# A change to a kernel

A Trainium2 kernel in raw Bass. Each change is traced through the code before it is run; then its result is given, and at the end why.

## The inputs

From the reference program:

~~~python
kernel_name = 'mk_xattn_seq_d4_seqx_r8_5ddc14'
~~~

The reference program's inputs, by name, type and shape:

~~~text
x: float32 [4, 256, 256]
ctx_2048: float32 [4, 256, 256]
mask_BxS2_bf1: bool [4, 256]
mask_BxS2_ik0: int32 [4, 256]
mask_Bx1xSxS2_ff0: float32 [4, 1, 256, 256]
L0_xattn_ln1_scale: float32 [256]
L0_xattn_ln1_offset: float32 [256]
L0_xattn_wq1: float32 [256, 2048]
L0_xattn_bq1: float32 [2048]
L0_xattn_wk1: float32 [256, 2048]
L0_xattn_bk1: float32 [2048]
L0_xattn_wv1: float32 [256, 2048]
L0_xattn_bv1: float32 [2048]
L0_xattn_wo1: float32 [2048, 256]
L0_xattn_bo1: float32 [256]
L0_xattn_bias_k1: float32 [1, 1, 16, 128]
L0_xattn_bias_v1: float32 [1, 1, 16, 128]
L0_xattn_ln2_scale: float32 [256]
L0_xattn_ln2_offset: float32 [256]
L0_xattn_wq2: float32 [256, 2048]
L0_xattn_bq2: float32 [2048]
L0_xattn_wk2: float32 [256, 2048]
L0_xattn_bk2: float32 [2048]
L0_xattn_wv2: float32 [256, 2048]
L0_xattn_bv2: float32 [2048]
L0_xattn_wo2: float32 [2048, 256]
L0_xattn_bo2: float32 [256]
L0_xattn_bias_k2: float32 [1, 1, 16, 128]
L0_xattn_bias_v2: float32 [1, 1, 16, 128]
L0_xattn_ln_mlp_scale: float32 [256]
L0_xattn_ln_mlp_offset: float32 [256]
L0_xattn_w_fc1: float32 [256, 1024]
L0_xattn_b_fc1: float32 [1024]
L0_xattn_w_fc2: float32 [1024, 256]
L0_xattn_b_fc2: float32 [256]
L1_xattn_ln1_w: float32 [256]
L1_xattn_ln1_b: float32 [256]
L1_xattn_q_w: float32 [256, 256]
L1_xattn_q_b: float32 [256]
L1_xattn_k_w: float32 [256, 256]
L1_xattn_k_b: float32 [256]
L1_xattn_v_w: float32 [256, 256]
L1_xattn_v_b: float32 [256]
L1_xattn_cproj_w: float32 [256, 256]
L1_xattn_cproj_b: float32 [256]
L1_xattn_ln2_w: float32 [256]
L1_xattn_ln2_b: float32 [256]
L1_xattn_fc_w: float32 [256, 1024]
L1_xattn_fc_b: float32 [1024]
L1_xattn_proj_w: float32 [1024, 256]
L1_xattn_proj_b: float32 [256]
L2_xattn_q_w: float32 [256, 256]
L2_xattn_q_b: float32 [256]
L2_xattn_kv_w: float32 [256, 512]
L2_xattn_kv_b: float32 [512]
L2_xattn_out_w: float32 [256, 256]
L2_xattn_out_b: float32 [256]
L2_xattn_postnorm_w: float32 [256]
L2_xattn_mlp_w1: float32 [256, 1024]
L2_xattn_mlp_b1: float32 [1024]
L2_xattn_mlp_w2: float32 [1024, 256]
L2_xattn_mlp_b2: float32 [256]
L3_xattn_Wq: float32 [256, 256]
L3_xattn_bq: float32 [256]
L3_xattn_Wk: float32 [256, 64]
L3_xattn_bk: float32 [64]
L3_xattn_Wv: float32 [256, 64]
L3_xattn_bv: float32 [64]
L3_xattn_Wo: float32 [256, 256]
L3_xattn_bo: float32 [256]
L3_xattn_gamma: float32 [256]
L3_xattn_beta: float32 [256]
~~~

## The kernel

This version passes the check below. Parts that the changes do not touch are left out, as marked.

~~~python
import math
from contextlib import ExitStack
import concourse.bass as bass
from concourse import mybir
F32 = mybir.dt.float32
F32R = mybir.dt.float32r
BF16 = mybir.dt.bfloat16
ALU = mybir.AluOpType
ACT = mybir.ActivationFunctionType
AX = mybir.AxisListType
NB = 4
TOK = 256
# ... lines 13 to 30 left out
def f32(ap):
    return ap.bitcast(F32)
# ... lines 33 to 55 left out
NROW = len(ROWS)
# ... lines 57 to 83 left out
def mm3(pe, o, wh, wl, xh, xl, first, last, skip=False):
    pe.matmul(o, wh, xh, start=first, stop=False, skip_group_check=skip)
    pe.matmul(o, wh, xl, start=False, stop=False, skip_group_check=skip)
    return pe.matmul(o, wl, xh, start=False, stop=last, skip_group_check=skip)
def ln_stats(dve, w, S, tag, k, src, scr, rms=False):
# ... lines 89 to 99 left out
def ln_rsqrt(pool, w, S, tag, k, scr, eps, neghalf, rms=False):
# ... lines 101 to 109 left out
def ln_norm(dve, w, S, tag, k, src, scr, rms=False):
# ... lines 111 to 167 left out
        self.S = Sems(nc, top)
# ... lines 169 to 191 left out
    S, r, p = c.S, k % 4, PIECES[k]
# ... lines 193 to 210 left out
    S, w = c.S, c.act_w
# ... lines 212 to 227 left out
    S, w = c.S, c.dve_w
# ... lines 229 to 236 left out
    S, w = c.S, c.pool_w
# ... lines 238 to 265 left out
NORMS = {0: [(2, "stats")], 1: [(2, "norm")], 3: [(2, "turn"), (2, "scale"), (3, "stats")],
         4: [(2, "parts"), (3, "norm")], 5: [(3, "turn"), (3, "scale")], 6: [(3, "parts")]}
def mlp_turn(c, s, b):
    S, w = c.S, c.pe_w
# ... lines 270 to 280 left out
    S, dve, w, m, scr = c.S, c.dve, c.dve_w, s.m, s.scr(c, b)
# ... lines 282 to 301 left out
def mlp_sp(c, s, prev, nxt):
    sp, w, S = c.sp, c.sp_w, c.S
    before_end(c, w, prev)
    sp.dma_start(s.b2[:], c.dram["rows"][s.row]).then_inc(S["ld_b2"], 16)
# ... lines 306 to 314 left out
    S, pe, w, m = c.S, c.pe, c.pe_w, s.m
# ... lines 316 to 333 left out
    S, act, w, m = c.S, c.act, c.act_w, s.m
# ... lines 335 to 342 left out
    S, dve, w, I = c.S, c.dve, c.dve_w, 16 * s.m + i
# ... lines 344 to 346 left out
def mlp_pe(c, s, prev, nxt):
    S, pe, w, m = c.S, c.pe, c.pe_w, s.m
# ... lines 349 to 372 left out
    for i in range(17):
# ... lines 374 to 380 left out
        for b, x in NORMS.get(i, ()):
            if x == "turn":
# ... lines 383 to 390 left out
    S, act, w, m = c.S, c.act, c.act_w, s.m
# ... lines 392 to 407 left out
    S, dve, w, m = c.S, c.dve, c.dve_w, s.m
# ... lines 409 to 435 left out
    S, pool, w, m = c.S, c.pool, c.pool_w, s.m
# ... lines 437 to 466 left out
    S = c.S
# ... lines 468 to 478 left out
AHEAD = {114: [(0, "stats")], 115: [(0, "norm")], 116: [(0, "turn"), (0, "scale")], 118: [(0, "parts")],
         119: [(1, "stats")], 120: [(1, "norm")], 121: [(1, "turn"), (1, "scale")], 127: [(1, "parts")]}
# ... lines 481 to 499 left out
def attn_sp(c, s):
    S, sp, w, dram = c.S, c.sp, c.sp_w, c.dram
# ... lines 502 to 520 left out
    sp.dma_start(s.bo[:], dram["rows"][ROWS["bo0"]]).then_inc(S["ld_bo"], 16)
    for t in range(NI + 4):
# ... lines 523 to 530 left out
        if t == 48:
            w.wait_ge(S["pool_xb"], 4)
            sp.dma_start(s.bo[:], dram["rows"][ROWS["bo1"]]).then_inc(S["ld_bo"], 16)
def attn_pe(c, s, nxt):
    S, pe, w = c.S, c.pe, c.pe_w
# ... lines 536 to 621 left out
    for t in range(NI + 4):
# ... lines 623 to 640 left out
        for b, x in AHEAD.get(t, ()):
            if x == "turn":
# ... lines 643 to 646 left out
    S, act, w = c.S, c.act, c.act_w
# ... lines 648 to 716 left out
def attn_dve(c, s, nxt):
    S, dve, w = c.S, c.dve, c.dve_w
# ... lines 719 to 758 left out
    def values_less(m):
        vb = s.VB[:].rearrange("p (a b) -> p a b", a=2)
        w.wait_ge(S["pe_v"], m + 1)
        w.wait_ge(S["pool_u"], m + 1)
        dve.tensor_tensor(vb, vb, s.U[:, m % 3, 0].unsqueeze(1).broadcast_to([128, 2, 256]), ALU.add
# ... lines 764 to 828 left out
            if k not in ON_POOL:
                piece_dve(c, k)
        if t == NI + 3:
            mlp_low(c, nxt, 0)
        if t >= 4 and (t - 4) % 16 == 15:
            residual((t - 4) // 16)
        if 3 <= t < NI + 3:
            heads_out(t - 3)
        if 2 <= t < NI + 2:
            probs(t - 2)
        if t // 16 < 7:
            n = t // 16 + 1
            if t % 16 == 7:
                stats(n)
            if t % 16 == 8:
                norm(n)
            if t % 16 == 10:
                scaled(n)
            if t % 16 == 11:
                tokens_low(n)
        if t == 62:
            key_biases(1)
        for b, x in AHEAD.get(t, ()):
            mlp_ahead_dve(c, nxt, b, x)
def attn_pool(c, s, nxt):
    S, pool, w = c.S, c.pool, c.pool_w
    def rsqrt(n):
        ln_rsqrt(pool, w, S, "ln", n, s.scr, 1e-5, c.neghalf)
    def out_bias(n):
        b = n % 4
        w.wait_ge(S["ln_xn"], n + 1)
        w.wait_ge(S["ld_bo"], 16 * (n // 4 + 1))
        for t in range(2):
            m = pool.tensor_tensor(c.X[:, 2 * b + t, :], c.X[:, 2 * b + t, :], s.bo[:], ALU.add)
        m.then_inc(S["pool_xb"])
    def key_column(i):
        a, b, h = dec(i)
        w.wait_ge(S["pe_s"], i - 1)
        w.wait_ge(S["dve_bk"], a + 1)
        pool.tensor_copy(s.KT[:, i % 2, :, 256:258], f32(s.BK[:, h])).then_inc(S["pool_kcol"])
    def value_rows(m):
        w.wait_ge(S[f"ld_u{m % 3}"], 16 * (m // 3 + 1))
        pool.tensor_tensor(s.U[:, m % 3, 0], s.U[:, m % 3, 0], s.U[:, m % 3, 1], ALU.subtract).then_inc(S["pool_u"])
    def probs(i):
        r = i % 4
        w.wait_ge(S["dve_rl"], i + 1)
        for t in range(2):
            m = pool.tensor_scalar(s.E[:, i % 3, t, 0:256], s.E[:, i % 3, t, 0:256], s.rl[:, r, t:t + 1], None,
                                   ALU.mult)
        m.then_inc(S["pool_p"])
    rsqrt(0)
    key_column(0)
    value_rows(0)
    out_bias(0)
    for t in range(NI + 4):
        if t + 1 < NI:
            key_column(t + 1)
        for place in range(2):
            for k in pieces_at(t, place):
                if k in ON_POOL:
                    piece_pool(c, k)
        if t < NI:
            probs(t)
        if t % 2 == 0 and t // 2 + 1 < NI // 2:
            value_rows(t // 2 + 1)
        if t // 16 < 7:
            if t % 16 == 7:
                rsqrt(t // 16 + 1)
            if t % 16 == 11:
                out_bias(t // 16 + 1)
        for b, x in AHEAD.get(t, ()):
            if x == "stats":
                mlp_rsqrt(c, nxt, b)
def attn_end(c, w):
    S = c.S
    w.wait_ge(S["pe_w"], NI)
    w.wait_ge(S["act_split"], 92)
    w.wait_ge(S["act_ot"], NI)
    split_done(S, w, 92)
    w.wait_ge(S["dve_x"], 8)
# ... lines 909 to 917 stand in the diff
               "pv": (16, 16, 32), "os": (16, 16, 32), "g": (16, 32, 32)}
IN_MLP = {1: {0: ["mask"], 4: ["maskrow"], 6: ["k0", "k1", "kh", "kl"], 7: ["v0", "v1", "va", "k_out", "mask_out"],
              8: ["stats"], 9: ["norm"], 10: ["turn", "scale"], 11: ["th", "tl", "res"], 12: ["q0", "q1", "qh", "ql"],
              13: ["q_out", "stats+"], 14: ["norm+"]},
          2: {0: ["mask"], 4: ["maskrow"], 6: ["k0", "k1", "kh", "kl"], 7: ["v0", "v1", "va", "k_out", "mask_out"],
              9: ["turn", "th", "tl", "res"], 10: ["q0", "q1", "qh", "ql"], 11: ["q_out", "x0", "x1", "xh", "xl"],
              12: ["x_out", "v2", "v3", "vb"]},
          3: {3: ["mask"], 6: ["k0", "kh", "kl"], 7: ["v0", "v1", "va", "k_out"], 8: ["maskparts"],
              9: ["turn", "th", "tl", "res"], 10: ["q0", "q1", "qh", "ql"], 11: ["q_out"]}}
# ... lines 927 to 944 stand in the diff
                  8: [(1, "stats")], 10: [(1, "norm")], 12: [(1, "turn"), (1, "scale")], 14: [(1, "parts")]},
              2: {2: [(0, "stats")], 5: [(0, "norm")], 8: [(0, "turn"), (0, "scale")], 11: [(0, "parts")],
                  14: [(1, "stats")], 17: [(1, "norm")], 20: [(1, "turn"), (1, "scale")], 23: [(1, "parts")]}}
PIECES_AT = {1: {}, 2: {1: 96, 4: 97, 7: 98, 10: 99}, 3: {}}
class Heads:
    def __init__(self, c, l, sl, n_x, Y, above):
        self.above = above
        self.l, self.W, self.n_x, self.Y = l, c.W[sl], n_x, Y
        self.nh, self.d, self.nkv = nh, d, nkv = {1: (16, 16, 16), 2: (16, 16, 16), 3: (32, 8, 8)}[l]
        self.nkt = nkt = 4 if l == 2 else 2
        self.NK = 128 * nkt
        self.units = nkt // 2
        self.G, self.L = GROUP[l], LAG[l]
        self.NR, self.NV = RING[l]
        self.P, self.KP = nh // 2, nkv if l == 3 else nkv // 2
        self.N = NB * self.P
        self.WD = WIDTH[l]
        self.TB = 2 * self.P * self.units // self.WD
        self.T = NB * self.TB
        self.four = 4 * self.units // self.WD
        self.R = 3 * d + (0 if l == 3 else 1)
        self.rep, self.rp = nh // nkv, 2 if l == 3 else 1
        self.nm_t = 2 if l != 3 else 1
        self.ch = 16 + {1: 2, 2: 5, 3: 8}[l]
        self.o = {n: sum(k[:l - 1]) for n, k in TILE_COUNTS.items()}
        self.SB, self.STB, self.OB, self.MB, self.RB, self.PB = c.B[1:3], c.B[3:5], c.B[0], c.B[5], c.B[6], c.B[7]
        self.n_po = 2 * (nh // 16)
        self.qh, self.ql, self.kh, self.kl = (c.stage[:, n, :].bitcast(F32R).rearrange("p (a b) -> p a b", a=2)
                                              for n in range(4))
        self.Q, self.K, self.V = {}, {}, {}
    def take_batch(self, j):
        self.main = self.main if self.Q else self.c_tiles()
        sb = self.main
        if j < self.NR:
            self.Q[j] = sb("Q", [128, self.P, 256], F32R)
            self.K[j] = sb("K", [128, self.KP, self.NK], F32R)
        self.V[j] = sb("V", [128, self.nkt, self.nkv, 32])
    def take_first(self, c):
        self.c_tiles = c.tiles
        self.rest = sb = c.tiles()
        self.take_batch(0)
        if self.l == 3:
            self.M3, self.MT = sb("M3", [128, 2, 2, 256]), sb("MT", [128, 2, 2, 256])
            self.MTh, self.MTl = sb("MTh", [128, 2, 512], F32R), sb("MTl", [128, 2, 512], F32R)
        else:
            self.mask = c.dram[f"mask{self.l}"]
            self.mraw = sb("mraw", [128, 2, 256], self.mask.dtype, self.above)
            self.mrow = sb("mrow", [128, 2, self.NK], F32R, self.above)
        if self.l == 2:
            self.xh, self.xl = sb("xh", [128, 2, 256], F32R), sb("xl", [128, 2, 256], F32R)
        self.vb, self.ob = sb("vb", [128, 256], F32, self.above), sb("ob", [128, 256], F32, self.above)
        self.qbs = sb("qbs", [128, 2], F32, self.above)
    def take_rest(self, c):
        for j in range(1, max(self.NR, self.NV)):
            self.take_batch(j)
        sb = self.main
        self.NPT = KEPT[self.l]
        self.PT = [sb("PT", [128, self.nkt, 256]) for _ in range(self.NPT)]
        self.nm = sb("nm", [128, 4, self.G, 2])
        self.np = sb("np", [128, 2, 2, 2, self.G // 2, 2], F32R)
        self.rows = sb("rows", [128, 2, 128], F32R)
        if self.l == 3:
            self.Em = sb("Em", [128, 4, 256], BF16)
        if self.l == 3:
            self.identR = sb("identR", [128, 128], F32R)
        sb = self.rest
        self.OS = sb("OS", [128, 2, self.nh // 4, 256])
        self.On = sb("On", [128, 2, 256])
        self.rl = sb("rl", [128, 2, self.nh], F32, self.above)
        self.OTh, self.OTl = sb("OTh", [128, 2, 256], F32R), sb("OTl", [128, 2, 256], F32R)
        if self.l == 3:
            self.gam, self.bet = sb("gam", [128, 256]), sb("bet", [128, 256])
            self.Yo = sb("Yo", [128, 2, 2, 256])
    def x_bank(self, b):
        return self.MB if b else self.PB
    def all(self, n):
        return TILE_COUNTS[n][self.l - 1]
    def chosen(self, b, steps):
        steps = [(b + (x[-1] == "+") - (x[-1] == "-"), x.rstrip("+-")) for x in steps]
        return [(b, x) for b, x in steps if b < NB]
    def during(self, i):
# ... lines 1026 to 1033 left out
    def posts_at(self, n):
        b, k = divmod(n - self.L - sum(MEET[self.l]) + 1, self.TB)
        if self.l == 3 and b == 3 and k in POSTS_LAST:
            return 3, POSTS_LAST[k]
        return (b - 1, POSTS[self.l].get(k, ())) if 0 < b < NB else (0, ())
# ... lines 1039 to 1056 left out
    def turns_at(self, n):
        g, r = divmod(n - TURN[self.l] + 1, self.G * self.units // self.WD)
# ... lines 1059 to 1067 left out
    S = c.S
# ... lines 1069 to 1093 left out
def prep_bank_free(s, w, S, b, x):
# ... lines 1095 to 1097 left out
        before = order[order.index(x) - 1]
    elif b:
        before, k, b = HELD[l][min(b - 1, 1)][-1], k - 1, b - 1
# ... lines 1101 to 1107 left out
    elif before == "v":
        w.wait_ge(S["v0"], k + 1)
    elif before == "w":
        w.wait_ge(S["v1"], b + 1)
# ... lines 1112 to 1115 left out
def heads_prep_sp(c, s, b, x):
    S, sp, w, dram, l = c.S, c.sp, c.sp_w, c.dram, s.l
# ... lines 1118 to 1123 left out
    def spread(P, rows, dst, n, sem):
        for y in range(2):
            at = slice(64 * y + n, 64 * y + n + 3 * d - 2, 3)
            src = P[64 * y:64 * y + 64] if rows == 128 else P[0:64, 0, :]
            sp.dma_start(f32(dst[at]), f32(src)).then_inc(S[sem], 16)
    if x == "mask" and l == 3:
# ... lines 1130 to 1134 left out
    elif x == "mask":
        if b >= 2:
            w.wait_ge(S["mask_row"], s.pk(b) - 1)
        sp.dma_start(s.mraw[:, j, :], s.mask[b]).then_inc(S[f"ld_mask{j}"], 16)
        if b == 0:
            sp.dma_start(s.vb[:], dram["rows"][ROWS[f"vb{l}"]]).then_inc(S["ld_vb"], 16)
            sp.dma_start(s.ob[:], dram["rows"][ROWS[f"ob{l}"]]).then_inc(S["ld_ob"], 16)
    if x == "mask" and l == 3 and b == 0:
        sp.dma_start(s.vb[:], dram["rows"][ROWS[f"vb{l}"]]).then_inc(S["ld_vb"], 16)
        sp.dma_start(s.ob[:], dram["rows"][ROWS[f"ob{l}"]]).then_inc(S["ld_ob"], 16)
    elif x == "mask_out":
# ... lines 1146 to 1150 left out
    elif x == "q_out":
        slot_free("q")
        w.wait_ge(S["hq"], s.pk(b) + 1)
        spread(s.qh, 128, s.Q[r], 0, "dma_hq")
        spread(s.qh, 128, s.Q[r], 1, "dma_hq")
        w.wait_ge(S["lq"], s.pk(b) + 1)
        spread(s.ql, 128, s.Q[r], 2, "dma_lq")
    elif x == "k_out":
        slot_free("k")
        rows, K = 64 if l == 3 else 128, s.K[r][:, :, 0:256]
        w.wait_ge(S["hk"], s.pk(b) + 1)
        spread(s.kh, rows, K, 0, "dma_hk")
        spread(s.kh, rows, K, 2, "dma_hk")
        w.wait_ge(S["lk"], s.pk(b) + 1)
        spread(s.kl, rows, K, 1, "dma_lk")
    elif x == "x_out":
        slot_free("k")
        K = s.K[r][:, :, 256:512]
        w.wait_ge(S["hx"], b + 1)
        spread(s.xh, 128, K, 0, "dma_hx")
        spread(s.xh, 128, K, 2, "dma_hx")
        w.wait_ge(S["lx"], b + 1)
        spread(s.xl, 128, K, 1, "dma_lx")
def heads_prep_pe(c, s, b, x):
    S, pe, w, l, W, ps = c.S, c.pe, c.pe_w, s.l, s.W, s.PB
# ... lines 1176 to 1195 left out
    if x == "turn":
# ... lines 1197 to 1203 left out
    elif x in ("q0", "q1"):
# ... lines 1205 to 1208 left out
        if x == "q1":
            z.then_inc(S["pq"])
    elif x in ("k0", "k1"):
# ... lines 1212 to 1214 left out
        if x == "k1" or l == 3:
            z.then_inc(S["pk"])
    elif x in ("v0", "v1"):
# ... lines 1218 to 1220 left out
        if x == "v1":
            z.then_inc(S["pe_v0"])
    elif x in ("x0", "x1"):
# ... lines 1224 to 1232 left out
        if x == "x1":
            z.then_inc(S["px"])
    elif x in ("v2", "v3"):
# ... lines 1236 to 1238 left out
        if x == "v3":
            z.then_inc(S["pe_v1"])
def heads_prep_act(c, s, b, x):
    S, act, w, l = c.S, c.act, c.act_w, s.l
    hTh = c.hTh[:, :, 0:256]
    def high(name, idx, bias, P, rows, n, ps=s.PB):
# ... lines 1245 to 1247 left out
        for m in range(n):
            z = act.activation(P[0:rows, m, :], ps[0:rows, m * 256:m * 256 + 256], ACT.Identity, bias=bias(m))
# ... lines 1250 to 1258 left out
    if x == "th" and l == 1:
# ... lines 1260 to 1262 left out
    elif x == "th":
# ... lines 1264 to 1266 left out
    elif x == "qh":
        w.wait_ge(S["qbs"], l)
        high("q", s.pk(b), lambda m: s.qbs[:, m:m + 1], s.qh, 128, 2)
    elif x == "kh":
        rows = 64 if l == 3 else 128
        high("k", s.pk(b), lambda m: c.col("kb", l, m)[0:rows], s.kh, rows, s.nm_t)
    elif x == "xh":
        high("x", b, lambda m: c.col("kb", l, m), s.xh, 128, 2, s.x_bank(b))
def heads_prep_dve(c, s, b, x):
    S, dve, w, l, d, nh = c.S, c.dve, c.dve_w, s.l, s.d, s.nh
    j, Xb, hTh, hTl = b % 2, c.X[:, 2 * b:2 * b + 2, :], c.hTh[:, :, 0:256], c.hTl[:, :, 0:256]
    def low(name, idx, bias, H, L, rows, n, ps=s.PB):
        w.wait_ge(S["h" + name], idx + 1)
        w.wait_ge(S["dma_l" + name], 32 * idx)
        for m in range(n):
            z = dve.scalar_tensor_tensor(out=L[0:rows, m, :], in0=ps[0:rows, m * 256:m * 256 + 256], scalar=bias(m),
                                         in1=f32(H[0:rows, m, :]), op0=ALU.add, op1=ALU.subtract)
        z.then_inc(S["l" + name])
    def values(half):
# ... lines 1286 to 1290 left out
        for t in range(2):
            z = dve.tensor_tensor(s.V[r][:, 2 * half + t, :, 0:d],
                                  s.PB[:, t * 256:t * 256 + wd].rearrange("p (h d) -> p h d", d=d),
                                  s.vb[:, 0:wd].rearrange("p (h d) -> p h d", d=d), ALU.add)
# ... lines 1295 to 1315 left out
    elif x == "tl":
# ... lines 1317 to 1319 left out
    elif x == "ql":
        low("q", s.pk(b), lambda m: s.qbs[:, m:m + 1], s.qh, s.ql, 128, 2)
    elif x == "kl":
        rows = 64 if l == 3 else 128
        if b == 0:
            dve.tensor_scalar(s.qbs[:], c.col("qb", l, 0, 2), QSCALE[s.ch], None, ALU.mult).then_inc(S["qbs"])
        low("k", s.pk(b), lambda m: c.col("kb", l, m)[0:rows], s.kh, s.kl, rows, s.nm_t)
    elif x == "xl":
        low("x", b, lambda m: c.col("kb", l, m), s.xh, s.xl, 128, 2, s.x_bank(b))
    elif x == "va":
        w.wait_ge(S["pe_v0"], s.pk(b) + 1)
        values(0)
    elif x == "vb":
        w.wait_ge(S["pe_v1"], b + 1)
        values(1)
def heads_prep_pool(c, s, b, x):
    S, pool, w, l, j = c.S, c.pool, c.pool_w, s.l, b % 2
    if x == "maskrow":
# ... lines 1338 to 1347 left out
    elif x == "res":
# ... lines 1349 to 1356 left out
def heads_post_pe(c, s, b, x):
    S, pe, w, l, W = c.S, c.pe, c.pe_w, s.l, s.W
# ... lines 1359 to 1372 left out
    elif x == "onT":
        w.wait_ge(S["h_on"], s.po(b + 1, 0))
        turn4(pe, s.MB, s.On, c.ident).then_inc(S["h_onT"])
    elif x in ("c0", "c1"):
# ... lines 1377 to 1385 left out
def heads_post_act(c, s, b, x):
    S, w = c.S, c.act_w
    if x == "oth":
# ... lines 1389 to 1391 left out
def heads_post_dve(c, s, b, x):
    S, dve, w, d, nh = c.S, c.dve, c.dve_w, s.d, s.nh
    if x[:2] == "on" and x != "onT":
# ... lines 1395 to 1404 left out
    elif x == "otl":
# ... lines 1406 to 1414 left out
    elif x == "fstats":
# ... lines 1416 to 1418 left out
    elif x == "fnorm":
        ln_norm(dve, w, S, "ln", 24 + b, s.Y[:, 2 * b:2 * b + 2, :], c.scr)
def heads_post_pool(c, s, b, x):
    S, pool, w = c.S, c.pool, c.pool_w
    if x == "fstats":
        ln_rsqrt(pool, w, S, "ln", 24 + b, c.scr, 1e-6, c.neghalf)
    elif x == "fnorm":
# ... lines 1426 to 1435 left out
def close_pe(c, s):
    S, pe, w, W, P = c.S, c.pe, c.pe_w, s.W, s.pk(3)
# ... lines 1438 to 1448 left out
    w.wait_ge(S["v0"], P + 1)
# ... lines 1450 to 1458 left out
        for e in range(2):
            o, k = 512 + e * 256, slice(t * 128, t * 128 + 128)
            z = mm3(pe, s.SB[t][:, 0:256], s.OTh[:, e, k], s.OTl[:, e, k], W[:, o:o + 256], W[:, CH + o:CH + o + 256],
                    e == 0, e == 1)
        z.then_inc(S["h_c"])
def close_act(c, s):
    S, w, P = c.S, c.act_w, s.pk(3)
    w.wait_ge(S["h_c"], P)
    for t in range(2):
        k = slice(t * 128, t * 128 + 128)
        w.wait_ge(S["h_onT"], P + 1 + t)
        c.act.copy(s.OTh[:, :, k], (s.PB, s.RB)[t][:, 0:256].rearrange("p (a b) -> p a b", a=2)).then_inc(S["h_oth"])
def close_dve(c, s):
    S, dve, w, d, P = c.S, c.dve, c.dve_w, s.d, s.pk(3)
    scr = c.scr
    st, mv, rs = scr["st"], scr["mv"], scr["rs"]
    def divided(t):
        v = (s.MB, s.RB)[t][:].rearrange("p (h c) -> p h c", c=32)
        rl = s.rl[:, t, 16:32]
        w.wait_ge(S["h_po"], s.po(3, 2 + t) + 1)
        dve.reciprocal(rl, v[:, :, d]).then_inc(S["h_rl"])
        w.wait_ge(S["h_rl"], s.po(3, 2 + t) + 1)
        dve.tensor_tensor(s.On[:, t, 16 * d:32 * d].rearrange("p (h d) -> p h d", d=d), v[:, :, 0:d],
                          rl.unsqueeze(2).broadcast_to([128, 16, d]), ALU.mult).then_inc(S["h_on"])
    def low(t):
        k = slice(t * 128, t * 128 + 128)
        w.wait_ge(S["h_oth"], P + 1 + t)
        dve.tensor_tensor(s.OTl[:, :, k], (s.PB, s.RB)[t][:, 0:256].rearrange("p (a b) -> p a b", a=2),
                          f32(s.OTh[:, :, k]), ALU.subtract).then_inc(S["h_otl"])
    def moments(t):
        X = s.Y[:, 6 + t, :]
        w.wait_ge(S["h_c"], P + 1 + t)
        w.wait_ge(S["h_xb"], P + 1)
        dve.tensor_tensor(X, s.SB[t][:, 0:256], X, ALU.add).then_inc(S["h_y"])
        w.wait_ge(S["h_y"], P + 1 + t)
        dve.bn_stats(st[:, t, :], X).then_inc(S["ln_stats"])
        w.wait_ge(S["ln_stats"], 28 + t)
        dve.bn_aggr(mv[:, t, :], st[:, t, :]).then_inc(S["ln_moments"])
        w.wait_ge(S["ln_moments"], 28 + t)
    def centred(t):
        w.wait_ge(S["ld_gam"], 16)
        w.wait_ge(S["st_out1"], 16)
        dve.scalar_tensor_tensor(out=s.Yo[:, 1, t, :], in0=s.Y[:, 6 + t, :], scalar=mv[:, t, 0:1], in1=s.gam[:],
                                 op0=ALU.subtract, op1=ALU.mult).then_inc(S["f_centred"])
    def scaled(t):
        w.wait_ge(S["f_centred"], t + 1)
        w.wait_ge(S["ln_rsqrt"], 28 + t)
        w.wait_ge(S["ld_bet"], 16)
        dve.scalar_tensor_tensor(out=s.Yo[:, 1, t, :], in0=s.Yo[:, 1, t, :], scalar=rs[:, 4 + t:5 + t], in1=s.bet[:],
                                 op0=ALU.mult, op1=ALU.add).then_inc(S["f_out"])
    w.wait_ge(S["h_onT"], P)
    for t in range(2):
        divided(t)
    w.wait_ge(S["h_c"], P)
    for t in range(2):
        low(t)
    moments(0)
    centred(0)
    moments(1)
    scaled(0)
    centred(1)
    scaled(1)
def close_pool(c, s):
    S, pool, w = c.S, c.pool, c.pool_w
    mv, rs = c.scr["mv"], c.scr["rs"]
    for t in range(2):
        w.wait_ge(S["ln_moments"], 28 + t)
        pool.tensor_scalar(rs[:, 2 + t:3 + t], mv[:, t, 1:2], 1e-6, None, ALU.add).then_inc(S["ln_eps"])
        w.wait_ge(S["ln_eps"], 28 + t)
        pool.tensor_tensor(rs[:, 4 + t:5 + t], rs[:, 2 + t:3 + t], c.neghalf[:, 0:1], ALU.pow).then_inc(S["ln_rsqrt"])
def close_sp(c, s):
    S, sp, w = c.S, c.sp, c.sp_w
    for t in range(2):
        w.wait_ge(S["f_out"], 4 + t)
        sp.dma_start(c.dram["out"][3][128 * t:128 * t + 128], s.Yo[:, 1, t, :]).then_inc(S["st_out1"], 16)
def heads_sp(c, s):
    S, sp, w, dram, l = c.S, c.sp, c.sp_w, c.dram, s.l
    def maxima_rows(g):
        b, pair, n = g * s.G // s.nh, g * s.G % s.nh // 2, s.G // 2
        w.wait_ge(S["t_rows"], s.o["g"] + g + 1)
# ... lines 1539 to 1545 stand in the diff
        sp.dma_start(s.bet[:], dram["rows"][ROWS["beta"]]).then_inc(S["ld_bet"], 16)
    for n in range(s.steps() + 1):
        for g in s.turns_at(n):
            maxima_rows(g)
        for b, x in s.preps(n - 1):
            heads_prep_sp(c, s, b, x)
        if l == 2 and n == 3 * s.TB + 1:
            spread_done(c, w, 2)
            for k in PIECES_AT[2].values():
                piece_sp(c, k)
        b, steps = s.posts_at(n - 2)
        if "fnorm" in steps:
            w.wait_ge(S["f_out"], b + 1)
            sp.dma_start(dram["out"][b].rearrange("(t p) d -> p t d", p=128), s.Yo[:, b % 2]
                         ).then_inc(S[f"st_out{b % 2}"], 16)
    if l == 3:
        close_sp(c, s)
        w.wait_ge(S["st_out0"], 32)
        w.wait_ge(S["st_out1"], 48)
def heads_pe(c, s, nxt):
    S, pe, w, l = c.S, c.pe, c.pe_w, s.l
    nh, nkt = s.nh, s.nkt
    def ready(b):
        for x in "qk":
            w.wait_ge(S["dma_h" + x], 64 * (s.pk(b) + 1))
            w.wait_ge(S["dma_l" + x], 32 * (s.pk(b) + 1))
        if l == 2:
            w.wait_ge(S["dma_hx"], 64 * (b + 1))
            w.wait_ge(S["dma_lx"], 32 * (b + 1))
        if l != 3:
            w.wait_ge(S[f"dma_mask{b % 2}"], 32 * (2 * (l - 1) + b // 2 + 1))
    def by_query(n):
        p, u, y = s.unit(n)
        q, r = p % s.P, p // s.P % s.NR
        at = slice(64 * y, 64 * y + s.R)
        w.wait_ge(S["t_mx"], s.o["mx"] + (n - 1) * (2 if l == 3 else 1))
        if l == 2:
            pe.matmul(s.SB[y][:], s.Q[r][at, q, u * 128:u * 128 + 128], s.K[r][at, q, :], start=True, stop=True
                      ).then_inc(S["t_s"])
            return
        for e in range(2):
            z = pe.matmul(s.SB[y][:, 256 * e:256 * e + 256], s.Q[r][at, q, 128 * e:128 * e + 128],
                          s.K[r][at, q // s.rp, :], start=True, stop=True)
        z.then_inc(S["t_s"])
    def by_key(n, e):
        p, u, y = s.unit(n)
        q, r, g = p % s.P, p // s.P % s.NR, 2 * p // s.G
        at, o = slice(64 * y, 64 * y + s.R + 2), (2 * u + e) * 128
        w.wait_ge(S[f"dma_rows{g % 2}"], 32 * ((s.o["g"] + g) // 2 + 1))
        w.wait_ge(S["t_ex"], s.o["ex"] + n - 1)
        if n < 2:
            w.wait_ge(S["m_x"], 4 * (l - 1) + 2)
        z = pe.matmul(s.STB[y][:, 256 * e:256 * e + 256], s.K[r][at, q // s.rp, o:o + 128], s.Q[r][at, q, :],
                      start=l != 3 or e == 0, stop=l != 3, skip_group_check=l == 3)
        if l != 3 and e == 1:
            z.then_inc(S["t_st"])
    def add_mask(n):
        b, bank = n // (s.WD * s.TB), s.STB[n % 2]
        w.wait_ge(S["mask_low"], b + 1)
        w.wait_ge(S["ident_r"], 1)
        pe.matmul(bank[:], s.identR[:], s.MTh[:, b % 2, :], start=False, stop=False, skip_group_check=True)
        pe.matmul(bank[:], s.identR[:], s.MTl[:, b % 2, :], start=False, stop=True, skip_group_check=True
                  ).then_inc(S["t_st"])
    def queries(n, y):
        if y == 0 and n < s.T and n % s.TB == 0:
            ready(n // s.TB)
        if y == 0 and n < 2:
            w.wait_ge(S["m_gelu"], 16 * l)
        for k in s.in_step(n)[y:y + 1]:
            by_query(k)
    def keys(n):
        if l == 3:
            for e in range(2):
                for k in s.in_step(n):
                    by_key(k, e)
            for k in s.in_step(n):
                add_mask(k)
        else:
            for k in s.in_step(n):
                by_key(k, 0)
                by_key(k, 1)
    def attend(gi, k):
        b, g = gi // (nh // 4), gi % (nh // 4)
        i0 = 4 * gi
        w.wait_ge(S["v0"], s.pk(b) + 1)
        if l == 2:
            w.wait_ge(S["v1"], b + 1)
# ... lines 1633 to 1664 left out
    for n in range(s.steps()):
# ... lines 1666 to 1682 left out
        for b, x in s.norms(n):
            if x == "turn":
                if b == 0:
                    w.wait_ge(S["v0"] if l == 1 else S["v1"], 4)
# ... lines 1687 to 1689 left out
def heads_act(c, s, nxt):
    S, act, w, l = c.S, c.act, c.act_w, s.l
# ... lines 1692 to 1704 left out
    def maxima_rows(g):
# ... lines 1706 to 1708 left out
        act.copy(s.rows[0:4 * s.G, g % 2, :], s.RB[0:4 * s.G, 0:128]).then_inc(S["t_rows"])
# ... lines 1710 to 1748 left out
    S, dve, w, l = c.S, c.dve, c.dve_w, s.l
# ... lines 1750 to 1787 left out
    S, pool, w, l = c.S, c.pool, c.pool_w, s.l
# ... lines 1789 to 1812 left out
def program(nc, x_in, ctx_in, mask1, mask2, mask3, mask3t, wts, cols_in, rows_in, vrows, ident_in, out):
    dram = {"x": x_in, "ctx": ctx_in, "mask1": mask1, "mask2": mask2, "mask3": mask3, "mask3t": mask3t, "wts": wts,
            "cols": cols_in, "rows": rows_in, "vrows": vrows, "ident": ident_in, "out": out}
    with ExitStack() as top:
        c = Common(nc, top, dram)
        S, sb = c.S, c.tiles()
# ... lines 1819 to 1884 left out
def layouts(i):
    import numpy as np
    A = {n: np.asarray(v) for n, v in i.items()}
# ... lines 1888 to 1942 left out
    rows = np.stack([A["L0_xattn_bo1"], A["L0_xattn_bo2"], A["L0_xattn_b_fc2"], A["L1_xattn_v_b"],
                     A["L1_xattn_cproj_b"], A["L1_xattn_proj_b"], kvb[1::2], A["L2_xattn_out_b"],
                     A["L2_xattn_mlp_b2"], vb3, A["L3_xattn_bo"], A["L3_xattn_gamma"], A["L3_xattn_beta"]])
    rows = np.ascontiguousarray(np.broadcast_to(rows[:, None, :], (NROW, 128, 256)))
# ... lines 1947 to 1951 left out
    return {"x": np.ascontiguousarray(A["x"]), "ctx": ctx,
            "mask1": m1,
            "mask2": m2, "mask3": m3, "mask3t": m3t,
            "wts": wts, "cols": cols, "rows": rows, "vrows": vrows, "ident": np.eye(128, dtype=np.float32)}
# ... lines 1956 to 1968 left out
~~~

## The check

Each version is built for the chip and then run in the instruction-level simulator with its race detector on. The run must end, and the outputs must be finite and agree with the reference within bounds. A version can fail by a data race, a semaphore race, a deadlock, NaN or inf, wrong values, a read of memory that it has not written, or a refusal by the build. The simulator fills memory that was never written with NaN and refuses most reads of bytes that still belong to an earlier tile.

## Change 1, to the kernel above

~~~diff
--- before.py
+++ after.py
@@ -909,9 +909,9 @@
     w.wait_ge(S["pool_p"], NI)
 RING = {1: (3, 3), 2: (2, 2), 3: (2, 2)}
 WIDTH = {1: 1, 2: 1, 3: 2}
-LAG = {1: 13, 2: 15, 3: 5}
+LAG = {1: 11, 2: 11, 3: 4}
 GROUP = {1: 4, 2: 2, 3: 4}
-TURN = {1: 3, 2: 4, 3: 1}
+TURN = {1: 3, 2: 3, 3: 1}
 MEET = {1: (2, 2), 2: (2, 4), 3: (1, 1)}
 KEPT = {1: 8, 2: 7, 3: 6}
 TILE_COUNTS = {"s": (64, 128, 128), "mx": (64, 128, 256), "st": (64, 128, 128), "ex": (64, 128, 128),
@@ -927,18 +927,18 @@
 IN_LAYER = {1: {0: ["mask", "turn", "scale"], 1: ["th", "res"], 2: ["tl", "k0"], 3: ["k1", "kh", "maskrow"],
                 4: ["kl", "k_out"], 5: ["q0", "mask_out"], 6: ["q1", "qh"], 7: ["ql", "q_out"], 9: ["v0"],
                 10: ["v1", "va"], 12: ["stats+"], 14: ["norm+"]},
-            2: {0: ["mask", "turn", "th"], 1: ["tl"], 2: ["res"], 4: ["q0"], 5: ["q1", "qh"], 6: ["ql", "maskrow"],
-                12: ["k0"], 13: ["k1", "kh"], 14: ["kl", "x0"], 15: ["x1", "xh"],
-                16: ["xl", "mask_out", "q_out", "k_out"], 17: ["x_out"], 20: ["v0"], 21: ["v1", "va"], 28: ["v2"],
-                29: ["v3", "vb"]},
+            2: {0: ["mask", "v2-"], 1: ["v3-", "vb-"], 4: ["turn", "th"], 5: ["tl"], 6: ["res"], 8: ["q0"],
+                9: ["q1", "qh"], 10: ["ql", "maskrow"], 16: ["k0"], 17: ["k1", "kh"], 18: ["kl", "x0"],
+                19: ["x1", "xh"], 20: ["xl", "mask_out", "q_out", "k_out"], 21: ["x_out"], 24: ["v0"],
+                25: ["v1", "va"]},
             3: {0: ["mask", "turn", "th", "tl", "res"], 2: ["q0"], 3: ["q1", "qh", "ql"], 5: ["k0", "kh", "kl"],
                 6: ["q_out", "k_out"], 8: ["v0", "v1", "va"], 10: ["maskparts"]}}
 ON_PE = {"turn", "q0", "q1", "k0", "k1", "x0", "x1", "v0", "v1", "v2", "v3"}
 HELD = {1: ("kvtq", "tkqv"), 2: ("kvtqxw", "tqkvw"), 3: ("kvtq", "tqkv")}
-POSTS = {1: {0: ["po0", "on0"], 1: ["po1", "on1"], 2: ["onT", "oth"], 3: ["otl"], 4: ["c0"], 5: ["c1", "y"]},
-         2: {2: ["po0", "on0"], 3: ["po1", "on1"], 5: ["onT", "oth"], 6: ["otl"], 18: ["c0"], 19: ["c1", "y"]},
-         3: {0: ["po0", "on0"], 1: ["po1", "on1"], 2: ["po2", "on2"], 3: ["po3", "on3"], 4: ["onT", "oth", "otl"],
-             6: ["c0", "c1", "y"], 7: ["fstats"], 8: ["fnorm"]}}
+POSTS = {1: {2: ["po0", "on0"], 3: ["po1", "on1"], 4: ["onT", "oth"], 5: ["otl"], 6: ["c0"], 7: ["c1", "y"]},
+         2: {10: ["po0", "on0"], 11: ["po1", "on1"], 13: ["onT", "oth"], 14: ["otl"], 18: ["c0"], 19: ["c1", "y"]},
+         3: {1: ["po0", "on0"], 2: ["po1", "on1"], 3: ["po2", "on2"], 4: ["po3", "on3"], 5: ["onT", "oth", "otl"],
+             7: ["c0", "c1", "y"], 8: ["fstats"], 9: ["fnorm"]}}
 POSTS_LAST = {9: ["po0", "on0"], 10: ["po1", "on1"]}
 POSTS_MLP = [["po0", "on0"], ["po1", "on1"], ["onT", "oth", "otl"], ["c0", "c1", "y"]]
 NEXT_NORMS = {1: {0: [(0, "stats")], 2: [(0, "norm")], 4: [(0, "turn"), (0, "scale")], 6: [(0, "parts")],
@@ -1539,7 +1539,8 @@
         for y in range(2):
             at = 64 * y + s.R
             sp.dma_start(f32(s.Q[b % s.NR][at:at + 2, pair:pair + n, :]),
-                           f32(s.rows[4 * n * y:4 * n * y + 4 * n, g % 2, :])).then_inc(S[f"dma_rows{g % 2}"], 16)
+                         f32(s.rows[4 * n * y:4 * n * y + 4 * n, g % 2, :])
+                         ).then_inc(S[f"dma_rows{g % 2}"], 16)
     mlp_end(c, w, l - 1)
     if l == 3:
         sp.dma_start(s.gam[:], dram["rows"][ROWS["gamma"]]).then_inc(S["ld_gam"], 16)
~~~

### Trace

1. The hunks in order.
 - Constants: `LAG` goes from 13/15/5 to 11/11/4, and `TURN[2]` from 4 to 3. They move attention and the maxima rows relative to the scores.
 - `IN_LAYER[2]`: the turn, q, k, x and v0/v1 steps move 4 later. `v2`, `v3`, `vb` (at 28, 29) become `v2-`, `v3-`, `vb-` at 0 and 1. Touched: `hTh`, bank `PB`, `x_bank`, `V`, `pe_v1`, `v1`.
 - `POSTS`: keys rise by 2 in layer 1. In layer 2, po/on/onT/otl rise by 8 and c0/c1 stay. In layer 3 all rise by 1, so `fnorm` goes from key 8 to key 9. Touched: `h_po`, `h_on`, `h_c`, `Yo`, `f_out`, `st_out0/1`.
 - `maxima_rows` in `heads_sp`: a line is re-wrapped.

2. Re-wrapped DMA. Destination `s.Q[b % s.NR][at:at + 2, pair:pair + n, :]`, source `s.rows[4 * n * y:4 * n * y + 4 * n, g % 2, :]` and increment `dma_rows{g % 2}` by 16 are the same tokens as before. Nothing moves.

3. Absolute steps of the posts. `posts_at` uses `divmod(n - self.L - sum(MEET[self.l]) + 1, self.TB)`.
 - Layer 1: key 0 sat at offset 13+4-1 = 16. Now key 2 sits at 11+4-1+2 = 16. All six keys keep their absolute step.
 - Layer 2: po0 sat at 15+6-1+2 = 22 and now sits at 11+6-1+10 = 26. c0 sat at 38 and now sits at 34.
 - Layer 3: po0 sat at 5+2-1+0 = 6 and now sits at 4+2-1+1 = 6.
 Within layer 2 the order is po0 26, po1 27, onT 29, otl 30, c0 34, c1 35, so c0 still follows otl. Relative to attention no post moves earlier, so the normal posts still follow their groups.

4. Layer 2 prep order. Does `th` overwrite `hTh` before the last reader? For b >= 1 the order is now turn 4, q 8-10, k 16-18, x 18-20, v0 24, then v2 at 0 of the next block, before that block's turn at 4. `HELD[2][1] = "tqkvw"` has the same order, w after v and before the next t. The chain stands in the printed part.

5. What batch does `v2-` name in the first block? `chosen` gives `b + (x[-1] == "+") - (x[-1] == "-")` and filters only `b < NB`. `IN_MLP[2]` still lists `v2`, `v3`, `vb` for batch 0 at step 12. If the first block is called with b = 1, as the `stats+` pairing of `IN_MLP[1]` and `IN_LAYER[1]` suggests, `v2-` yields batch 0 a second time, with extra increments of `pe_v1` and `v1` and a second write of `V[0]`. Whether that call filters it is in the left-out lines (`preps`). This stays a possible fault, not a shown one.

6. Last batch in layer 2. For b = 3 the step falls in the block whose base is 4, and 4-1 = 3 < NB, so it is kept. Attention for block 3 starts 11 or more steps after 96, while vb runs near 97, and `attend` waits `w.wait_ge(S["v1"], b + 1)`. Without the duplicate this closes.

7. Layer 3 posts by hand. `Heads` gives nh = 32, P = 16, units = 1, WD = 2, so TB = 2*16*1/2 = 16 and T = 64. The offset is now n - 4 - 2 + 1 = n - 5.
 - First: fnorm at key 9, n = 5+16+9 = 30, gives b = 1, k = 9, returning batch 0.
 - Middle: n = 46 gives b = 2, k = 9, batch 1.
 - Last: n = 62 gives divmod(57, 16) = (3, 9), due to return batch 2.

8. Does anything stand in front of that last return? The code reads `if self.l == 3 and b == 3 and k in POSTS_LAST: return 3, POSTS_LAST[k]`. `POSTS_LAST = {9: ["po0", "on0"], 10: ["po1", "on1"]}` is unchanged. Key 9 is in it, so n = 62 returns `(3, ["po0", "on0"])` and never reaches `POSTS[3][9]`. Before the change fnorm had key 8, which is not in `POSTS_LAST`, so batch 2 got `(2, ["fnorm"])` and key 9 held nothing else. The collision is new. It drops `fnorm` of batch 2 from everything driven by `posts_at`.

9. What the missing step was to signal. In `heads_sp`, `if "fnorm" in steps:` waits `f_out` at b + 1 and stores `dram["out"][b]` with `st_out{b % 2}` plus 16. Stores run for batch 0 (`st_out0` to 16) and batch 1 (`st_out1` to 16). Batch 2's store, which would bring `st_out0` to 32, is not issued. `close_sp` raises only `st_out1`. Then `heads_sp` ends with `w.wait_ge(S["st_out0"], 32)`. The Trainium skill's DMA page has a transfer bring its completion semaphore up by 16, so one store leaves 16 and the wait never ends.

10. A check of `f_out` on the same path. `close_sp` waits `f_out` at 4 + t, that is 4 and 5. `close_dve` raises it in `scaled(0)` and `scaled(1)`, two counts. The earlier target b + 1 means one count per fnorm, three in the passing code (3+2 = 5). Now 2+2 = 4, so the wait for 5 at t = 1 also stands for ever. The queue stops there even before the `st_out0` wait.

11. Could another step make up the count? `POSTS_LAST` has no fnorm, `close_dve` handles only rows `6 + t` of `Y`, i.e. batch 3, and the only `st_out0` increment in the printed store code is the fnorm branch. The `fstats` key 8 at b = 3 is still returned for batch 2, so the `ln_*` moments targets 28 + t are not what stops.

12. Forecast. The dropped fnorm for batch 2 is certain on every schedule, since it follows from fixed tables and printed arithmetic. It leaves SP waiting for `f_out` 5 and `st_out0` 32. The duplicate of batch 0's v2 in layer 2 could show as a race earlier, but rests on an unseen line and ranks below. A deadlock is expected.

Verdict before the run: it deadlocks (chance of passing: 3 in 100).

### Result

The version deadlocked.

~~~text
DeadlockException: Deadlock detected!
simulate(): machine quiescent with 1 timeline(s) still parked — deadlock:
  Core 0: SP is stuck at I-18797 (DMACopy, kernel.py:1533): s_f_out (Sem233) is 4 and must be >= 5. Everything found on this core that adds to it has run; DVE I-21902 (TensorScalarPtr, kernel.py:1507) is the last in program order.
~~~

## Trying a fix

Steps 8 to 10 found it: Sem233, `f_out`, is 4 where the second `close_sp` store needs 5, because `POSTS_LAST` key 9 hides batch 2's `fnorm`. Shifting the two `POSTS_LAST` keys by one, like the other layer 3 posts, frees key 9 and restores that step.

~~~diff
--- before.py
+++ after.py
@@ -940,5 +940,5 @@
          3: {1: ["po0", "on0"], 2: ["po1", "on1"], 3: ["po2", "on2"], 4: ["po3", "on3"], 5: ["onT", "oth", "otl"],
              7: ["c0", "c1", "y"], 8: ["fstats"], 9: ["fnorm"]}}
-POSTS_LAST = {9: ["po0", "on0"], 10: ["po1", "on1"]}
+POSTS_LAST = {10: ["po0", "on0"], 11: ["po1", "on1"]}
 POSTS_MLP = [["po0", "on0"], ["po1", "on1"], ["onT", "oth", "otl"], ["c0", "c1", "y"]]
 NEXT_NORMS = {1: {0: [(0, "stats")], 2: [(0, "norm")], 4: [(0, "turn"), (0, "scale")], 6: [(0, "parts")],
~~~

At n = 62 `fnorm` of batch 2 is returned again, so `f_out` reaches 5 and `st_out0` 32. The last posts fall at n = 63 and 64, their absolute steps before the change, and keep their order. The left-out `steps()` likely covers 64. The main risk is step 5's possible duplicate of batch 0 in layer 2, whose wrong values the deadlock may have hidden. Chance of passing: 77 in 100.

The patched version passed the check.

The run confirms that, with batch 2's `fnorm` returned again, both closing waits are met; the patched version was not run on a chip. The patch cures the fault and gives up no part of the change: the two last posts keep the absolute steps they had before it. That `steps()` reaches n = 64 was a guess at a left-out line, marked as likely. The other hunks passed together; none was tested alone.

## Why change 1 failed

The deciding rule comes from the code: `posts_at` asks the special table first, so in layer 3, while its `b` is 3, a key in `POSTS_LAST` shadows the same key of the ordinary table, which there serves batch 2. Before the change the two tables shared no key there.

The kernel would hang on a chip too (not run): no instruction supplies the fifth count, and the Trainium skill's page on debugging hangs lists unsatisfiable semaphore waits as a cause of hangs.

The trace in hindsight. The forecast was right, by the real cause. Steps 8 and 10 decided it, and both hold. Step 4 is weak: it asks about `hTh` but closes on the order in `HELD`, with part of `prep_bank_free` left out. Step 5's doubt about a second batch 0 `v2` rested on the left-out `preps` and a guessed call. The patched version keeps the same `IN_LAYER[2]` and `IN_MLP[2]` and passes the check, so whatever the hidden lines do there, the checker finds no fault in it.

To carry over. When step keys in a schedule table are shifted, look for an override table on the same keys and recompute which entry each key returns wherever the override applies. Then recount the increments against the closing waits.
